# A change to a kernel

A Trainium2 kernel in raw Bass for eight cores. Each change is traced through the code before it is run; then its result is given, and at the end why.

## The inputs

The reference program's inputs, by name, type and shape, before any split over the cores:

~~~text
L0_attn_x: float32 [16, 1024, 256]
L0_attn_W_ret: float32 [256, 256]
L0_attn_b_ret: float32 [256]
L0_attn_ln1_scale: float32 [256]
L0_attn_ln1_bias: float32 [256]
L0_attn_W1: float32 [256, 1024]
L0_attn_b1: float32 [1024]
L0_attn_W2: float32 [1024, 256]
L0_attn_b2: float32 [256]
L0_attn_ln2_scale: float32 [256]
L0_attn_ln2_bias: float32 [256]
L0_ffn_W_fc: float32 [1024, 256]
L0_ffn_ln_w: float32 [1024]
L0_ffn_ln_b: float32 [1024]
L0_ffn_W_proj: float32 [256, 1024]
~~~

## The kernel

This version passes the check below. Parts that the changes do not touch are left out, as marked.

~~~python
from contextlib import ExitStack
import concourse.bass as bass
from concourse import mybir
F32 = mybir.dt.float32
F16 = mybir.dt.float16
U32 = mybir.dt.uint32
ALU = mybir.AluOpType
ACT = mybir.ActivationFunctionType
AX_X = mybir.AxisListType.X
P = 128
H = 256
F = 1024
KC = H // P
FC = F // P
TILES = 4
# ... lines 16 to 22 left out
NORM_SCALE = 2.0 ** 10
PART_SCALE = 2.0 ** 14
GATE_SCALE = 2.0 ** 6
EPS = 1e-5
COLUMNS, _next = {}, 0
for _name, _width in (("b_ret", KC), ("s1", KC), ("bias1", KC), ("b1", FC), ("ln_w", FC), ("ln_b", FC)):
    COLUMNS[_name] = (_next, _next + _width)
    _next += _width
N_COLUMNS = _next
# ... lines 32 to 46 stand in the diff
VARIANCE_AT, CENTRE_AT, OUT_AT = 1, 2, {2: (3, 4), 3: (3, 5)}
OUT_FIRST_AT = (1, 2)
PARTS_AT = 5
def preln_retention_ffn_ternary_kernel(nc, x, W_ret, W1, W2, W_fcT, W_projT, columns, b_rows, out):
    B, S, _ = x.shape
# ... lines 52 to 58 left out
    with ExitStack() as ctx:
        def sb(name, shape, dt=F32):
            return ctx.enter_context(nc.sbuf_tensor(name, shape, dt))
        def sem(name):
            return ctx.enter_context(nc.semaphore(name))
        wret_hi, wret_lo = sb("wret_hi", [P, KC, H], F16), sb("wret_lo", [P, KC, H], F16)
        w1_hi, w1_lo = sb("w1_hi", [P, KC, F], F16), sb("w1_lo", [P, KC, F], F16)
        w2_hi, w2_lo = sb("w2_hi", [P, FC, H], F16), sb("w2_lo", [P, FC, H], F16)
        qfc = sb("qfc", [P, KC, F], F16)
        qproj = sb("qproj", [P, FC, H], F16)
        wret_raw, w1_raw = sb("wret_raw", [P, KC, H]), sb("w1_raw", [P, KC, F])
        wfc_raw, wproj_raw = sb("wfc_raw", [P, KC, F]), sb("wproj_raw", [P, FC, H])
        cols = sb("cols", [P, N_COLUMNS])
        bret_half, b1_full, gate_col = sb("bret_half", [P, KC]), sb("b1_full", [P, FC]), sb("gate_col", [P, FC])
        rows = sb("rows", [P, len(ROWS), H])
        cs_row, bp_row = sb("cs_row", [P, H]), sb("bp_row", [P, H])
        def column(name):
            return cols[:, slice(*COLUMNS[name])]
        s1_row, hbias_row, b2_row, s2_row, bias2_row = (rows[:, n] for n in range(len(ROWS)))
        ident, ones = sb("ident", [P, P]), sb("ones", [P, P])
        halves = sb("halves", [P, TOK])
# ... lines 80 to 86 stand in the diff
        sq_sum, sq_all = sb("sq_sum", [P, 8]), sb("sq_all", [P, 8])
        root, pow2, ipow2, part_inv = (sb(n, [P, 8]) for n in ("root", "pow2", "ipow2", "part_inv"))
        w1_inv, w1s_total = sb("w1_inv", [P, KC]), sb("w1s_total", [P, 1])
        ret_scale, w1_scale, w2_scale, gate_back, lnb_back = (
            sb(n, [P, 1]) for n in ("ret_scale", "w1_scale", "w2_scale", "gate_back", "lnb_back"))
        lnb_scaled, rest = sb("lnb_scaled", [P, FC]), sb("rest", [P, 2 * FC])
# ... lines 93 to 106 left out
        scratch = [work[:, 4 * n:4 * n + 4].rearrange("p c n -> p (c n)") for n in range(2)]
        g_sum = [work[:, 2 * n:2 * n + 2] for n in range(2)]
        x0_of = [x0, z, x0, x0]
        x1_of = [x1[:, 0], x1[:, 1], wproj_raw[:, 0:TILES], w1_raw[:, 0].rearrange("p (t n) -> p t n", n=H)]
        x2T_second = w1_raw[:, 1].bitcast(F16).rearrange("p (h c n) -> p h c n", h=2, n=TOK)
# ... lines 112 to 114 left out
        w1_product = y[:].rearrange("p s t n -> p s (t n)")
        w2_junk = g2T_hi[:].rearrange("p c n -> p (c n)").bitcast(F32)
        VARIANCE = {"x": (NORM_SCALE ** -2, EPS * NORM_SCALE ** -2), "h": (NORM_SCALE ** -2, EPS),
                    "z": (1.0, EPS), "1": (NORM_SCALE ** -2, EPS * NORM_SCALE ** -2)}
        parts = wret_raw[:].rearrange("p c n -> p (c n)").bitcast(F16).rearrange("p (c m) -> p c m", m=P)
        part_rows = w1_raw[:, 0, 0:H]
        pick_cs, pick_bp = w1_raw[:, 0, H:H + P], w1_raw[:, 0, H + P:2 * H]
        LN = ("x", "h", "z", "1")
        bn = {n: sb(f"bn_{n}", [P, TILES, 6]) for n in LN}
        mv = {n: sb(f"mv_{n}", [P, TILES, 2]) for n in LN}
        var_eps = {n: sb(f"var_eps_{n}", [P, TILES]) for n in LN + ("g",)}
        neg_mean = {n: sb(f"neg_mean_{n}", [P, TILES]) for n in LN}
# ... lines 127 to 131 left out
        front = [ctx.enter_context(nc.psum_tensor(f"front{j}", [P, HALF], F32)) for j in range(2)]
# ... lines 133 to 136 left out
        def ring_banks(first):
            return [ring[first][:], ring[first + 1][:]]
        def transposed_to(last_x2=False):
            return [bank[:].rearrange("p t d -> p (t d)") for bank in acc] if last_x2 else [bank[:] for bank in front]
# ... lines 141 to 147 stand in the diff
        totals_ret, totals_w1, totals_w2, totals_abs = (
            sem(n) for n in ("totals_ret", "totals_w1", "totals_w2", "totals_abs"))
        dve_setup = sem("dve_setup")
        ret_scaled, w1_scaled, w2_scaled = sem("ret_scaled"), sem("w1_scaled"), sem("w2_scaled")
# ... lines 152 to 158 stand in the diff
        parts_zeroed, parts_ready, picks_ready = sem("parts_zeroed"), sem("parts_ready"), sem("picks_ready")
        part_sums, parts_copied, part_totals, ternary_rows_ready = (
            sem(n) for n in ("part_sums", "parts_copied", "part_totals", "ternary_rows_ready"))
        x_first = [sem("x_first0"), sem("x_first1")]
        x_loaded, y_stored = [sem("x_loaded0"), sem("x_loaded1")], [sem("y_stored0"), sem("y_stored1")]
        bn_done = {n: sem(f"bn_done_{n}") for n in LN}
        st_ready = {n: sem(f"st_ready_{n}") for n in LN}
        eps_added = {n: sem(f"eps_added_{n}") for n in LN + ("g",)}
        rs_done = {n: sem(f"rs_done_{n}") for n in LN + ("g",)}
        x0_ready, xbias_ready = sem("x0_ready"), sem("xbias_ready")
        x0_transposed, x0_hi, x0_lo = sem("x0_transposed"), sem("x0_hi"), sem("x0_lo")
        gates_ready, tanh_ready, scan_ready = sem("gates_ready"), sem("tanh_ready"), sem("scan_ready")
        ret_back, hs_ready = sem("ret_back"), sem("hs_ready")
        xhat_ready, hmul_done, hres_ready = sem("xhat_ready"), sem("hmul_done"), sem("hres_ready")
        xh_transposed, xh_hi, xh_lo = sem("xh_transposed"), sem("xh_hi"), sem("xh_lo")
        up1, gelu1, g1_hi, g1_lo = sem("up1"), sem("gelu1"), sem("g1_hi"), sem("g1_lo")
        down1, z_ready = sem("down1"), sem("z_ready")
        zn_done, zmul_done, z_shifted, x1_ready = (sem(n) for n in ("zn_done", "zmul_done", "z_shifted", "x1_ready"))
        x2_ready, x1b_ready, gback_ready = sem("x2_ready"), sem("x1b_ready"), sem("gback_ready")
        x2_transposed, x2_hi, x2_lo = sem("x2_transposed"), sem("x2_hi"), sem("x2_lo")
        up2, gelu2 = sem("up2"), sem("gelu2")
        g2_hi, g2_lo, squared = sem("g2_hi"), sem("g2_lo"), sem("squared")
        g_started, g_added, sq_added = sem("g_started"), sem("g_added"), sem("sq_added")
        g_totals, sq_totals, g_means, g_diff = (
            sem(n) for n in ("g_totals", "sq_totals", "g_means", "g_diff"))
        down2, centred, y_ready = sem("down2"), sem("centred"), sem("y_ready")
        x0_first = sem("x0_first")
# ... lines 186 to 190 left out
        def back_at(k):
            return BACK_SECOND_AT if k == 0 else RET_AT
# ... lines 193 to 198 left out
        def statx_at(k):
            return {0: STATX0_AT, 1: STATX1_AT}.get(k, STATX_AT)
# ... lines 201 to 211 left out
        def _(sp):
# ... lines 213 to 216 left out
            def weight(dst, src, name):
                sp.dma_start(dst, src.rearrange("(c p) d -> p c d", p=P)).then_inc(loaded[name], 16)
            for j in range(2):
                sp.dma_start(x_in[:, 0, 2 * j:2 * j + 2], tokens(x_flat, 0, 2 * j, 2)).then_inc(x_first[j], 16)
            weight(wret_raw[:], W_ret, "W_ret")
            weight(w1_raw[:], W1, "W1")
            load(1)
            weight(w2_raw, W2, "W2")
# ... lines 225 to 231 stand in the diff
                    load(k + 3)
                if runs(k - 2):
                    b = k - 2
                    step = store_tiles(b)
# ... lines 236 to 242 left out
        def _(pool):
            pool.memset(warm[:], 1.0).then_inc(constants, 1)
            pool.memset(ones[:], 1.0).then_inc(constants, 1)
            pool.memset(ident[:], 0.0).then_inc(constants, 1)
            pool.wait_ge(constants, 3)
            pool.affine_select(out=ident[:], in_=ident[:], compare_op=ALU.not_equal, fill=1.0,
                               base=0, pattern=[[-1, P]], channel_multiplier=1).then_inc(constants, 1)
# ... lines 250 to 265 stand in the diff
            def normalise(dst, src, n, done, first=0):
                for t in range(first, TILES):
                    last = pool.tensor_scalar(dst[:, t], src[:, t], neg_mean[n][:, t:t + 1],
                                              rstd[n][:, t:t + 1], ALU.add, ALU.mult)
# ... lines 270 to 287 stand in the diff
                    .then_inc(gback_ready, 1)
            def add_bias(b):
                pool.tensor_tensor(x_bias[:, b % 2], x_in[:, b % 2], over_tiles(bias2_row), ALU.add)\
                    .then_inc(xbias_ready, 1)
            def add_square(b, c):
# ... lines 293 to 296 left out
                pool.tensor_tensor(total, total, square[:, square_home(b, c)], ALU.add).then_inc(sq_added, 1)
# ... lines 298 to 300 left out
            def residual(b):
                pool.wait_ge(xhat_ready, nth(b, 1, 1))
                pool.tensor_tensor(h_res[:, b % 2], xhat[:], over_tiles(s1_row), ALU.mult).then_inc(hmul_done, 1)
                pool.wait_ge(hmul_done, nth(b, 1, 1))
                pool.tensor_tensor(h_res[:, b % 2], h_res[:, b % 2], over_tiles(hbias_row), ALU.add)\
                    .then_inc(hres_ready, 1)
            def x2_out(b):
                inverse_root("1", b)
                normalise(x2, x1_of[b], "1", x2_ready)
            def add_row(b):
# ... lines 311 to 313 left out
                pool.tensor_tensor(x1_of[b], x1_of[b], over_tiles(bp_row), ALU.add).then_inc(x1b_ready, 1)
            def pick_rows():
                pool.wait_ge(b1_ready, 1)
                for pick, base, step in ((pick_cs, P // 2 - 1, -1), (pick_bp, -P // 2, 1)):
                    pool.affine_select(out=pick, in_=ones[:], compare_op=ALU.is_ge, fill=0.0,
                                       base=base, pattern=[[0, P]], channel_multiplier=step).then_inc(picks_ready, 1)
            def z_normalised(k):
                inverse_root("z", k)
# ... lines 322 to 325 left out
            def z_to_x1(k):
                pool.wait_ge(zmul_done, k)
                pool.tensor_tensor(x1_of[k], x1_of[k], x_bias[:, k % 2], ALU.add).then_inc(x1_ready, 1)
# ... lines 329 to 363 left out
            def second_layers():
# ... lines 365 to 376 left out
                for c in range(1, squares_added(LAST) + 1):
                    add_square(LAST, c)
                    if c == 1:
                        gate_roots(2)
# ... lines 381 to 397 stand in the diff
            first_layers()
            second_layers()
        @block.scalar
        def _(act):
            act.dma_start(cols[:], columns).then_inc(loaded["cols"], 16)
            act.wait_ge(constants, 2)
            act.activation(warm_act[:], ones[:, 0:1], ACT.Gelu_apprx_tanh)
            def high_parts(b, dst, transposed, done, banks=transposed_to()):
                for m in range(KC):
                    act.wait_ge(transposed, nth(b, KC, m + 1))
                    act.activation(dst[:, m], banks[m], ACT.Copy).then_inc(done, 1)
            def gates_tanh(b):
                for m in range(KC):
# ... lines 411 to 420 stand in the diff
                raw = (wfc_raw, wproj_raw)[n]
                chunks = raw.shape[1] // 2
                flat = raw[:, half * chunks:(half + 1) * chunks].rearrange("p c d -> p (c d)")
                dst = scratch[n][:, half * F:(half + 1) * F]
                act.activation(dst, flat, ACT.Sign, bias=nthr[:, n:n + 1], scale=-1.0).then_inc(signs_done, 1)
                act.wait_ge(signs_done, 2 * n + half + 1)
                act.activation(dst, dst, ACT.Relu).then_inc(below_done[n], 1)
            def w2_high(half):
                cut = slice(half * FC // 2, (half + 1) * FC // 2)
                act.activation(w2_hi[:, cut], w2_raw[:, cut], ACT.Copy, scale=part_inv[:, S_W2:S_W2 + 1])\
                    .then_inc(w2_hi_done, 1)
            def gelu_second(b, c):
                g = ring[c % NG]
                act.wait_ge(up2, nth(b, FC, c + 1))
                act.activation(g[:], g[:], ACT.Gelu, scale=1.0 / NORM_SCALE).then_inc(gelu2, 1)
            def squares(b, c):
                if c == 0:
                    dst = g_sum[b % 2][:, 1]
                    if b >= 2:
                        act.wait_ge(sq_totals, nth(b - 2, 1, 1))
                else:
                    dst = square[:, square_home(b, c)]
                    if nth(b, FC - 1, c) > SQ:
                        act.wait_ge(sq_added, nth(b, FC - 1, c) - SQ)
                act.activation(dst, ring[c % NG][:], ACT.Square).then_inc(squared, 1)
# ... lines 446 to 449 left out
            def gelu_and_high(k, c):
# ... lines 451 to 455 left out
                act.activation(g1T_hi[:, c], g[:], ACT.Copy, scale=part_inv[:, S_GELU:S_GELU + 1])\
                    .then_inc(g1_hi, 1)
            def step(k):
                for c in range(FC):
# ... lines 460 to 465 left out
                    if k == 0 and c == TANH_SECOND_AT:
                        gates_tanh(k + 1)
                    if k == 0 and c in BELOW_AT:
                        below(*BELOW_AT[c])
# ... lines 470 to 473 left out
                for c in range(FC):
                    if k == 1:
                        second(k - 1, c)
                    if c == (XHAT_AT if k == 1 else 0) and runs(k + 1):
# ... lines 478 to 483 stand in the diff
                squares(b, c)
                if c == 0:
                    start_sum(b)
            def second_layers():
# ... lines 488 to 492 left out
            act.wait_ge(loaded["W_ret"], 16)
            act.activation(square[:, 0], wret_raw[:].rearrange("p c n -> p (c n)"), ACT.Square,
                           accum_out=sq_sum[:, S_RET:S_RET + 1]).then_inc(sums_ret, 1)
# ... lines 496 to 499 left out
            act.wait_ge(loaded["W1"], 16)
            for kc in range(KC):
                act.activation(w1_junk[:, kc], w1_raw[:, kc], ACT.Square, accum_out=w1_sq[:, kc:kc + 1])\
# ... lines 503 to 505 left out
            act.wait_ge(loaded["W2"], 16)
            act.activation(w2_junk, w2_raw.rearrange("p c n -> p (c n)"), ACT.Square,
                           accum_out=sq_sum[:, S_W2:S_W2 + 1]).then_inc(sums_w2, 1)
            high_parts(1, x0T_hi, x0_transposed, x0_hi, ring_banks(0))
            act.wait_ge(w1_scaled, 2)
# ... lines 511 to 521 stand in the diff
            second_layers()
        @block.vector
        def _(dve):
            count = [0]
            def go(instruction):
                count[0] += 1
                instruction.then_inc(dve_setup, 1)
            def settle():
                dve.wait_ge(dve_setup, count[0])
            def link(instruction):
                go(instruction)
                settle()
            def small_columns():
                dve.wait_ge(loaded["cols"], 16)
                for n, name in enumerate(("b1", "bias1", "ln_w", "ln_b")):
                    go(dve.tensor_reduce(out=small[:, n:n + 1], in_=column(name), axis=AX_X, op=ALU.max,
                                         apply_absolute_value=True))
                go(dve.tensor_tensor(s1_sq[:], column("s1"), column("s1"), ALU.mult))
                link(dve.tensor_scalar(bret_half[:], column("b_ret"), 0.5, None, ALU.mult))
                go(dve.tensor_tensor(sq_sum[:, S_B1:S_BIAS1 + 1], small[:, 0:2], small[:, 0:2], ALU.mult))
                link(dve.tensor_tensor(sq_sum[:, S_LNW:S_LNB + 1], small[:, 2:4], small[:, 2:4], ALU.mult))
            def power_roots(n, squares):
                link(dve.tensor_scalar(sq_all[:, n], squares, 2.0 ** -120, 4.0, ALU.max, ALU.mult))
                link(dve.tensor_scalar(root[:, n].bitcast(U32), sq_all[:, n].bitcast(U32), 1, 0x7F800000,
                                       ALU.logical_shift_right, ALU.bitwise_and))
                link(dve.reciprocal(ipow2[:, n], root[:, n]))
            def powers(n, done, value):
                dve.tensor_scalar(part_inv[:, n], ipow2[:, n], PART_SCALE * 2.0 ** -64, None, ALU.mult)\
                    .then_inc(done, 1)
                link(dve.tensor_scalar(pow2[:, n], root[:, n], 2.0 ** 64, None, ALU.mult))
                dve.wait_ge(done, value)
            def retention_scale():
                dve.wait_ge(totals_ret, 1)
                power_roots(slice(S_RET, S_RET + 1), ring[0][:, 0:1])
                powers(slice(S_RET, S_RET + 1), ret_scaled, 1)
                dve.tensor_scalar(ret_scale[:], pow2[:, S_RET:S_RET + 1], 0.5 / (NORM_SCALE * PART_SCALE), None,
                                  ALU.mult).then_inc(ret_scaled, 1)
            def retention_low():
                dve.wait_ge(wret_hi_done, 1)
                dve.scalar_tensor_tensor(wret_lo[:], wret_raw[:], part_inv[:, S_RET:S_RET + 1], wret_hi[:],
                                         ALU.mult, ALU.subtract).then_inc(wret_lo_done, 1)
            def w1_squares():
                dve.wait_ge(sums_w1, KC)
                link(dve.tensor_tensor(w1s_sq[:], w1_sq[:], s1_sq[:], ALU.mult))
                for n, src in ((S_W1, w1s_sq), (S_W1_RAW, w1_sq)):
                    dve.tensor_reduce(out=sq_sum[:, n:n + 1], in_=src[:], axis=AX_X, op=ALU.add)\
                        .then_inc(squares_w1, 1)
            def w1_root():
                dve.wait_ge(totals_w1, 1)
                power_roots(slice(S_W1, S_W1 + 1), ring[2][:, 0:1])
            def w1_scales():
                powers(slice(S_W1, S_W1 + 1), w1_scaled, 1)
                dve.tensor_scalar(w1_inv[:], column("s1"), part_inv[:, S_W1:S_W1 + 1], None, ALU.mult)\
                    .then_inc(w1_scaled, 1)
                link(dve.tensor_scalar(w1_scale[:], pow2[:, S_W1:S_W1 + 1], 1.0 / (NORM_SCALE * PART_SCALE), None,
                                       ALU.mult))
            def hidden_sums():
                go(dve.tensor_copy(sq_all[:, S_W1_RAW:S_BIAS1 + 1], ring[2][:, 1:4]))
                go(dve.tensor_copy(w1s_total[:], ring[2][:, 0:1]))
            def hidden_scales():
                dve.wait_ge(totals_w2, 1)
                gelu_sq = sq_all[:, S_GELU:S_GELU + 1]
                settle()
                go(dve.tensor_copy(sq_all[:, S_W2:S_LNB + 1], w2_sums))
                link(dve.tensor_tensor(gelu_sq, gelu_sq, sq_all[:, S_BIAS1:S_BIAS1 + 1], ALU.mult))
                link(dve.tensor_scalar(gelu_sq, gelu_sq, float(KC), sq_all[:, S_B1:S_B1 + 1], ALU.mult, ALU.add))
                link(dve.scalar_tensor_tensor(gelu_sq, w1s_total[:], float(H), gelu_sq, ALU.mult, ALU.add))
                power_roots(slice(S_GELU, S_LNB + 1), sq_all[:, S_GELU:S_LNB + 1])
                powers(slice(S_GELU, S_LNB + 1), w2_scaled, 1)
                dve.wait_ge(b1_products, 1)
                dve.tensor_tensor(b1_full[:], b1_sums, column("b1"), ALU.add).then_inc(b1_ready, 1)
            def thresholds():
                dve.wait_ge(totals_abs, 1)
                dve.tensor_scalar(thr[:], abs_sums_all, 0.5 / (H * F), 0.5e-6, ALU.mult, ALU.add)\
# ... lines 596 to 619 stand in the diff
                flat, flat_dst = (t[:, cut].rearrange("p c d -> p (c d)") for t in (raw, dst))
                dve.wait_ge(below_done[n], half + 1)
# ... lines 622 to 629 stand in the diff
                settle()
                for src, at, left in sources:
                    go(dve.tensor_tensor(left, src[:], parts[:, :, at], ALU.subtract))
                settle()
                for _, at, left in sources:
                    go(dve.tensor_copy(parts[:, :, at + 1], left))
                settle()
                for _, at, left in sources:
                    dve.tensor_tensor(parts[:, :, at + 2], left, parts[:, :, at + 1], ALU.subtract)\
                        .then_inc(parts_ready, 1)
            def copy_parts():
                dve.wait_ge(part_sums, 1)
                dve.tensor_copy(part_rows, front[0][:, 0:H]).then_inc(parts_copied, 1)
            def ternary_rows():
                dve.wait_ge(part_totals, 1)
# ... lines 645 to 652 stand in the diff
                for t in range(TILES):
                    last = dve.bn_aggr(mv[n][:, t], bn[n][:, t])
                last.then_inc(st_ready[n], 1)
            def moments(n, src):
                for t in range(TILES):
                    last = dve.bn_stats(bn[n][:, t], src[:, t])
                last.then_inc(bn_done[n], 1)
# ... lines 660 to 669 left out
            def normalise(b, dst, src, n, done, tiles=TILES):
                dve.wait_ge(rs_done[n], nth(b, 1, 1))
                for t in range(tiles):
                    last = dve.tensor_scalar(dst[:, t], src[:, t], mv[n][:, t, 0:1],
                                             rstd[n][:, t:t + 1], ALU.subtract, ALU.mult)
                last.then_inc(done, 1)
            def low_parts(b, dst_hi, dst_lo, hi_done, lo_done, banks=transposed_to()):
                for m in range(KC):
                    dve.wait_ge(hi_done, nth(b, KC, m + 1))
                    dve.tensor_tensor(dst_lo[:, m], banks[m], dst_hi[:, m], ALU.subtract).then_inc(lo_done, 1)
            def scan(b, chunks=range(KC)):
                for m in chunks:
                    dve.wait_ge(tanh_ready, nth(b, KC, m + 1))
                    dve.tensor_tensor_scan(ret[:, b % 2, m], halves[:], front[m][:],
                                           -2.0 if b % 2 == 0 else ret[:, 0, m, TOK - 1:TOK],
                                           ALU.mult, ALU.add).then_inc(scan_ready, 1)
            def residual_in(b):
                for j in range(2):
                    dve.wait_ge(ret_back, nth(b, 2, j + 1))
                    dve.scalar_tensor_tensor(hs[:, 2 * j:2 * j + 2].rearrange("p t d -> p (t d)"),
                                             front[j][:], NORM_SCALE / 4,
                                             x0_of[b][:, 2 * j:2 * j + 2].rearrange("p t d -> p (t d)"),
                                             ALU.mult, ALU.add).then_inc(hs_ready, 1)
                dve.wait_ge(hs_ready, nth(b, 2, 2))
                statistics("h", b, hs)
            def gate_means(b):
                dve.wait_ge(g_totals, nth(b, 1, 1))
                total = totals_of(b, 0)
                dve.tensor_scalar(neg_mean_g[:], total, -1.0 / F, None, ALU.mult).then_inc(g_means, 1)
# ... lines 699 to 706 left out
            def centre(b):
                dve.wait_ge(g_means, nth(b, 2, 2))
                dve.wait_ge(down2, nth(b, 1, 1))
                for t in range(TILES):
                    product = acc_of(b)[t // 2][:, t % 2]
                    last = dve.scalar_tensor_tensor(y[:, 0, t] if b == 0 else product, cs_row[:],
                                                    neg_mean_g[:, t:t + 1], product, ALU.mult, ALU.add)
                last.then_inc(centred, 1)
            def finish_out(b, j):
# ... lines 716 to 720 left out
                for t in (2 * j, 2 * j + 1):
                    src = y[:, 0, t] if b == 0 else acc_of(b)[t // 2][:, t % 2]
                    dve.scalar_tensor_tensor(y[:, b % 2, t], src, g_back[:, t:t + 1],
                                             x1_of[b][:, t], ALU.mult, ALU.add).then_inc(y_ready, 1)
            def add_gates(b, c):
# ... lines 726 to 731 left out
                dve.tensor_tensor(total, ring[c % NG][:], total, ALU.add).then_inc(g_added, 1)
            def low_gates(b, c):
# ... lines 734 to 737 left out
                dve.scalar_tensor_tensor(g2T_lo[:, c], ring[c % NG][:], gate_col[:, c:c + 1],
                                         g2T_hi[:, c], ALU.mult, ALU.subtract).then_inc(g2_lo, 1)
# ... lines 740 to 752 left out
            def first_normalised(k):
                x1_k = x1_of[k]
                dve.wait_ge(st_ready["z"], nth(k, 1, 1))
                for t in range(TILES):
                    last = dve.scalar_tensor_tensor(x1_k[:, t], z[:, t], mv["z"][:, t, 0:1], s2_row,
                                                    ALU.subtract, ALU.mult)
                last.then_inc(z_shifted, 1)
# ... lines 760 to 762 left out
                for t in range(TILES):
                    last = dve.scalar_tensor_tensor(x1_k[:, t], x1_k[:, t], rstd["z"][:, t:t + 1],
                                                    x_bias[:, k % 2, t], ALU.mult, ALU.add)
                last.then_inc(x1_ready, 1)
# ... lines 767 to 793 left out
            def step(k):
# ... lines 795 to 798 left out
                for c in range(FC):
                    if runs(k):
                        dve.wait_ge(g1_hi, nth(k, FC, c + 1))
                        dve.scalar_tensor_tensor(g1T_lo[:, c], ring[c % NG][:], part_inv[:, S_GELU:S_GELU + 1],
                                                 g1T_hi[:, c], ALU.mult, ALU.subtract).then_inc(g1_lo, 1)
# ... lines 804 to 844 left out
            for j in range(2):
                dve.wait_ge(x_first[j], 16)
                for t in (2 * j, 2 * j + 1):
                    last = dve.bn_stats(bn["x"][:, t], x_in[:, 0, t])
            last.then_inc(bn_done["x"], 1)
# ... lines 850 to 857 left out
            scan(0)
            w1_root()
            w1_scales()
            residual_in(0)
# ... lines 862 to 867 stand in the diff
            for k in range(BLOCKS):
                step(k)
            second_layers()
        @block.tensor
        def _(pe):
# ... lines 873 to 875 left out
            def transposes(src, done, banks=transposed_to()):
                for m in range(KC):
                    for t in range(TILES):
                        last = pe.transpose(banks[m][:, t * P:(t + 1) * P], src[:, t, m * P:(m + 1) * P], ident[:])
                    last.then_inc(done, 1)
            def over_partitions(dst, src, done):
                pe.matmul(dst, ones[:], src, start=True, stop=True).then_inc(done, 1)
            def bias_products(c0, c1):
                for c in range(c0, c1):
                    for kc in range(KC):
                        last = pe.matmul(b1_sums[:, c:c + 1], w1_raw[:, kc, c * P:(c + 1) * P],
                                         column("bias1")[:, kc:kc + 1], start=(kc == 0), stop=(kc == KC - 1))
                if c1 == FC:
                    last.then_inc(b1_products, 1)
            def products(dst, parts, first=True, last=True, **kw):
                for n, (lhsT, rhs) in enumerate(parts):
                    mm = pe.matmul(dst, lhsT, rhs, start=first and n == 0, stop=last and n == len(parts) - 1, **kw)
                return mm
            def gates(b):
                for m in range(KC):
                    for kc in range(KC):
                        if m == 0:
                            pe.wait_ge(x0_lo, nth(b, KC, kc + 1))
                        mm = products(front[m][:], ((wret_hi[:, kc, m * P:(m + 1) * P], x0T_hi[:, kc]),
                                                    (wret_hi[:, kc, m * P:(m + 1) * P], x0T_lo[:, kc]),
                                                    (wret_lo[:, kc, m * P:(m + 1) * P], x0T_hi[:, kc])),
                                      first=kc == 0, last=kc == KC - 1)
# ... lines 903 to 916 left out
                    pe.wait_ge(g_added, nth(b, FC - 1, c))
                pe.wait_ge(squared, nth(b, FC, c + 1))
                pe.wait_ge(g2_lo, nth(b, FC, c + 1))
            def up_first(k, c):
# ... lines 921 to 928 stand in the diff
                        if k == 0:
                            pe.wait_ge(w1_lo_done, kc + 1)
                    products(ring[c % NG][:], ((w1_hi[:, kc, cols_c], xhT_hi[:, kc]),
                                               (w1_lo[:, kc, cols_c], xhT_hi[:, kc])), first=kc == 0, last=False)
                for kc in range(KC):
                    if c == 0:
                        pe.wait_ge(xh_lo, nth(k, KC, kc + 1))
                    mm = products(ring[c % NG][:], ((w1_hi[:, kc, cols_c], xhT_lo[:, kc]),),
                                  first=False, last=kc == KC - 1)
                mm.then_inc(up1, 1)
            def down_first(k, c):
                pe.wait_ge(g1_lo, nth(k, FC, c + 1))
                for t in range(TILES):
                    toks = slice(t * P, (t + 1) * P)
                    mm = products(acc[t // 2][:, t % 2], ((g1T_hi[:, c, toks], w2_hi[:, c]),
                                                          (g1T_hi[:, c, toks], w2_lo[:, c]),
                                                          (g1T_lo[:, c, toks], w2_hi[:, c])),
                                  first=c == 0 and t % 2 == 0, last=c == FC - 1, skip_group_check=True)
                    if c == FC - 1 and t % 2:
                        mm.then_inc(down1, 1)
            def up_second(b, c):
# ... lines 950 to 953 left out
                if b == 0 and c == 0:
                    pe.wait_ge(ternary_done, 4)
                products(ring[c % NG][:], [
                    (qfc[:, kc, c * P:(c + 1) * P], part[:, kc])
                    for kc in range(KC) for part in x2T[b % 2]]).then_inc(up2, 1)
            def totals(b, n):
# ... lines 960 to 967 left out
                for t in range(TILES):
                    for j, part in enumerate(parts_of):
                        last = pe.matmul(totals_of(b, n)[:, t:t + 1], part[:, t * P:(t + 1) * P], ones[:, 0:1],
                                         start=(j == 0), stop=(j == len(parts_of) - 1))
                last.then_inc((g_totals, sq_totals)[n], 1)
            def down_second(b, c):
                pe.wait_ge(g2_lo, nth(b, FC, c + 1))
                for t in range(TILES):
                    toks = slice(t * P, (t + 1) * P)
                    mm = products(acc_of(b)[t // 2][:, t % 2], ((g2T_hi[:, c, toks], qproj[:, c]),
                                                          (g2T_lo[:, c, toks], qproj[:, c])),
                                  first=c == 0 and t % 2 == 0, last=c == FC - 1, skip_group_check=True)
                if c == FC - 1:
                    mm.then_inc(down2, 1)
            def part_products():
                pe.wait_ge(xh_lo, nth(2, KC, KC))
                pe.wait_ge(parts_ready, 2)
                for c in range(FC):
                    last = pe.matmul(front[0][:, 0:H], parts[:, c], qproj[:, c], start=(c == 0), stop=(c == FC - 1))
                last.then_inc(part_sums, 1)
# ... lines 988 to 992 left out
                    .then_inc(part_totals, 1)
            def starts_early(k):
                return k == 2
            def step(k):
# ... lines 997 to 1005 stand in the diff
                        if k == 0 and c == LAG:
                            pe.wait_ge(b1_ready, 1)
                            pe.wait_ge(abs_read, 1)
                        if k == 0 and (c - LAG) % (FC // 2) == 0:
# ... lines 1010 to 1028 left out
                    if k == 0 and c == FC + LAG - 1:
                        pe.wait_ge(xhat_ready, nth(1, 1, 1))
                        transposes(xhat, xh_transposed)
                    if k == 2 and c == FC + LAG - 2:
                        pe.wait_ge(x2_lo, nth(1, KC, KC))
                        pe.wait_ge(xhat_ready, nth(3, 1, 1))
# ... lines 1035 to 1041 left out
                if k == 1:
                    for c in range(early(k), FC + LAG2):
# ... lines 1044 to 1052 left out
                        if c == XHAT_AT:
                            pe.wait_ge(xhat_ready, nth(k + 1, 1, 1))
# ... lines 1055 to 1094 left out
            over_partitions(ring[0][:, 0:1], sq_sum[:, S_RET:S_RET + 1], totals_ret)
# ... lines 1096 to 1100 left out
            pe.wait_ge(wret_lo_done, 1)
            gates(0)
            pe.wait_ge(squares_w1, 2)
            over_partitions(ring[2][:, 0:4], sq_sum[:, S_W1:S_BIAS1 + 1], totals_w1)
            pe.wait_ge(loaded["W1"], 16)
            pe.wait_ge(loaded["cols"], 16)
            bias_products(0, BIAS_FIRST)
# ... lines 1108 to 1123 stand in the diff
CORES = 8
AS_THEY_ARE = ("L0_attn_W_ret", "L0_attn_W1", "L0_attn_W2")
TRANSPOSED = ("L0_ffn_W_fc", "L0_ffn_W_proj")
AS_COLUMNS = ("L0_attn_b_ret", "L0_attn_ln1_scale", "L0_attn_ln1_bias", "L0_attn_b1", "L0_ffn_ln_w", "L0_ffn_ln_b")
AS_ROWS = ("L0_attn_ln1_scale", "L0_attn_ln1_bias", "L0_attn_b2", "L0_attn_ln2_scale", "L0_attn_ln2_bias")
def kernel(**inputs):
# ... lines 1130 to 1138 left out
    shared["rows"] = np.concatenate([np.asarray(inputs[name]) for name in AS_ROWS])
# ... lines 1140 to 1147 left out
~~~

## The check

Each version is built for the chip and then run in the instruction-level simulator with its race detector on. The run must end, and the outputs must be finite and agree with the reference within bounds. A version can fail by a data race, a semaphore race, a deadlock, NaN or inf, wrong values, a read of memory that it has not written, or a refusal by the build. The simulator fills memory that was never written with NaN and refuses most reads of bytes that still belong to an earlier tile.

## Change 1, to the kernel above

~~~diff
--- before.py
+++ after.py
@@ -32,15 +32,16 @@
 ROWS = ("s1", "bias1", "b2", "s2", "bias2")
 S_RET, S_W1, S_W1_RAW, S_B1, S_BIAS1, S_W2, S_LNW, S_LNB = range(8)
 S_GELU = S_W1_RAW
+W1_FIRST = slice(0, F // 4)
+W1_REST = (slice(F // 4, F // 2), slice(F // 2, F))
 X0T_AT, GATES_AT, STAT1_AT, RET_AT, X2T_AT = 1, 3, 2, 5, 6
 STATX_AT = 2
 XHAT_AT = 2
-TANH_SECOND_AT, SCAN_SECOND_AT, BACK_SECOND_AT, STATX0_AT = 1, 1, 3, 6
-ABS_TOTALS_AT = 1
+TANH_SECOND_AT, SCAN_SECOND_AT, BACK_SECOND_AT, STATX0_AT = 1, 1, 3, 7
 X1_FIRST_AT, STAT1_FIRST_AT, STATX1_AT, X2T_FIRST_AT = 1, 2, 7, 7
 STAT1_LATE_AT = 5
 BIAS_FIRST = 2
-BELOW_AT = {2: (0, 0), 3: (0, 1), 5: (1, 0), 6: (1, 1)}
+BELOW_AT = {3: (0, 0), 4: (0, 1), 5: (1, 0), 6: (1, 1)}
 BY_VECTOR = 3
 STATZ_FIRST_AT, STATZ_LAST_AT, STAT1_LAST_AT = 1, 0, 3
 X2T_SECOND_AT = {1: 3, 2: 6}
@@ -80,7 +81,7 @@
         expo = sb("expo", [P, TILES])
         warm = sb("warm", [P, TOK], F16)
         warm_act = sb("warm_act", [P, 1])
-        abs_sum = sb("abs_sum", [P, 2])
+        abs_sum = sb("abs_sum", [P, 3])
         thr, nthr = sb("thr", [P, 2]), sb("nthr", [P, 2])
         small = sb("small", [P, 4])
         s1_sq, w1_sq, w1s_sq = sb("s1_sq", [P, KC]), sb("w1_sq", [P, KC]), sb("w1s_sq", [P, KC])
@@ -141,7 +142,7 @@
         def totals_of(b, n):
             return (acc[n][:, 0] if b == LAST - 1 else front[n])[:, 0:TILES]
         b1_sums, w2_sums, abs_sums_all = acc[1][:, 0, 0:FC], acc[1][:, 0, FC:FC + 3], acc[0][:, 0, 0:2]
-        loaded = {n: sem(f"loaded_{n}") for n in ("W_ret", "W1", "W2", "W_fc", "W_proj", "cols", "rows")}
+        loaded = {n: sem(f"loaded_{n}") for n in ("W_ret", "W1", "W2", "W_fc", "W_proj0", "W_proj1", "cols", "rows")}
         constants = sem("constants")
         sums_ret, sums_w1, sums_w2, sums_abs = (sem(n) for n in ("sums_ret", "sums_w1", "sums_w2", "sums_abs"))
         squares_w1 = sem("squares_w1")
@@ -152,7 +153,8 @@
         b1_products, b1_ready = sem("b1_products"), sem("b1_ready")
         wret_hi_done, w1_hi_done, w2_hi_done = sem("wret_hi_done"), sem("w1_hi_done"), sem("w2_hi_done")
         wret_lo_done, w1_lo_done, w2_lo_done = sem("wret_lo_done"), sem("w1_lo_done"), sem("w2_lo_done")
-        w1_product_done = sem("w1_product_done")
+        w1_product_done, w1_lo_rest = sem("w1_product_done"), sem("w1_lo_rest")
+        scales_done = sem("scales_done")
         rows_ready, abs_read, ternary_done = sem("rows_ready"), sem("abs_read"), sem("ternary_done")
         nthr_ready, signs_done = sem("nthr_ready"), sem("signs_done")
         below_done = [sem("below_done0"), sem("below_done1")]
@@ -225,7 +227,9 @@
             weight(wfc_raw[:], W_fcT, "W_fc")
             sp.dma_start(rows[:].rearrange("p n d -> p (n d)"), b_rows.partition_broadcast(P))\
                 .then_inc(loaded["rows"], 16)
-            weight(wproj_raw[:], W_projT, "W_proj")
+            for half in range(2):
+                weight(wproj_raw[:, half * FC // 2:(half + 1) * FC // 2],
+                       W_projT[half * F // 2:(half + 1) * F // 2, :], f"W_proj{half}")
             for k in range(-1, BLOCKS + 2):
                 if runs(k + 3) and runs(k + 1):
                     sp.wait_ge(xbias_ready, nth(k + 1, 1, 1))
@@ -250,16 +254,17 @@
             pool.memset(expo[:], -0.5).then_inc(constants, 1)
             pool.memset(halves[:], 0.5).then_inc(constants, 1)
             pool.wait_ge(constants, 6)
-            def inverse_root(n, b):
+            def inverse_root(n, b, negated=True):
                 if n == "g":
                     pool.wait_ge(g_diff, nth(b, 1, 1))
                     pool.tensor_scalar(var_eps[n][:], mean_sq[:], EPS, EPS, ALU.add, ALU.max)\
                         .then_inc(eps_added[n], 1)
                 else:
                     pool.wait_ge(st_ready[n], nth(b, 1, 1))
-                    pool.tensor_scalar(var_eps[n][:], mv[n][:, :, 1], *VARIANCE[n], ALU.mult, ALU.add)
-                    pool.tensor_scalar(neg_mean[n][:], mv[n][:, :, 0], -1.0, None, ALU.mult)\
-                        .then_inc(eps_added[n], 1)
+                    last = pool.tensor_scalar(var_eps[n][:], mv[n][:, :, 1], *VARIANCE[n], ALU.mult, ALU.add)
+                    if negated:
+                        last = pool.tensor_scalar(neg_mean[n][:], mv[n][:, :, 0], -1.0, None, ALU.mult)
+                    last.then_inc(eps_added[n], 1)
                 pool.wait_ge(eps_added[n], nth(b, 1, 1))
                 pool.tensor_tensor(rstd[n][:], var_eps[n][:], expo[:], ALU.pow).then_inc(rs_done[n], 1)
                 pool.wait_ge(rs_done[n], nth(b, 1, 1))
@@ -270,18 +275,32 @@
                 last.then_inc(done, 1)
             def over_tiles(row):
                 return row[:, None, :].to_broadcast([P, TILES, H])
-            def w1_scaled_half(half):
-                cut = slice(half * F // 2, (half + 1) * F // 2)
-                for kc in range(KC):
-                    pool.tensor_scalar(w1_product[:, kc, cut], w1_raw[:, kc, cut], w1_inv[:, kc:kc + 1], None,
-                                       ALU.mult).then_inc(w1_product_done, 1)
-            def w1_low(half):
-                cut = slice(half * F // 2, (half + 1) * F // 2)
-                pool.wait_ge(w1_product_done, KC * (half + 1))
+            def w1_scaled_part(part, kc):
+                pool.tensor_scalar(w1_product[:, kc, W1_REST[part]], w1_raw[:, kc, W1_REST[part]],
+                                   w1_inv[:, kc:kc + 1], None, ALU.mult).then_inc(w1_product_done, 1)
+            def w1_low(part):
+                cut = W1_REST[part]
+                pool.wait_ge(w1_product_done, KC * (part + 1))
                 for kc in range(KC):
                     pool.wait_ge(w1_hi_done, kc + 1)
                     pool.tensor_tensor(w1_lo[:, kc, cut], w1_product[:, kc, cut], w1_hi[:, kc, cut], ALU.subtract)\
-                        .then_inc(w1_lo_done, 1)
+                        .then_inc(w1_lo_rest, 1)
+            def output_scales():
+                pool.wait_ge(b1_ready, 1)
+                pool.wait_ge(loaded["cols"], 16)
+                pool.tensor_scalar(w2_scale[:], pow2[:, S_W2:S_W2 + 1], pow2[:, S_GELU:S_GELU + 1],
+                                   PART_SCALE ** -2, ALU.mult, ALU.mult).then_inc(scales_done, 1)
+                pool.tensor_scalar(gate_back[:], pow2[:, S_LNW:S_LNW + 1], 1.0 / GATE_SCALE, None, ALU.mult)\
+                    .then_inc(scales_done, 1)
+                pool.tensor_scalar(lnb_back[:], pow2[:, S_LNB:S_LNB + 1], 1.0 / GATE_SCALE, None, ALU.mult)\
+                    .then_inc(scales_done, 1)
+                for dst, name, at in ((gate_col, "ln_w", S_LNW), (lnb_scaled, "ln_b", S_LNB)):
+                    pool.tensor_scalar(dst[:], column(name), ipow2[:, at:at + 1], GATE_SCALE * 2.0 ** -64,
+                                       ALU.mult, ALU.mult).then_inc(scales_done, 1)
+            def bias_rows():
+                pool.wait_ge(loaded["rows"], 16)
+                pool.tensor_scalar(s1_row, s1_row, 1.0 / NORM_SCALE, None, ALU.mult).then_inc(rows_ready, 1)
+                pool.tensor_tensor(hbias_row, hbias_row, b2_row, ALU.add).then_inc(rows_ready, 1)
             def gate_roots(b):
                 inverse_root("g", b)
                 pool.tensor_scalar(g_back[:], rstd["g"][:], gate_back[:, 0:1], None, ALU.mult)\
@@ -381,17 +400,21 @@
                 gate_roots(LAST)
             inverse_root("x", 0)
             normalise(x0, x_in[:, 0], "x", x0_ready, BY_VECTOR)
+            pool.wait_ge(wret_lo_done, 1)
+            pool.memset(parts, 0.0).then_inc(parts_zeroed, 1)
             next_x(1)
             pool.wait_ge(w1_scaled, 2)
             pool.wait_ge(sums_w1, KC)
-            w1_scaled_half(0)
-            inverse_root("h", 0)
-            pool.wait_ge(xhat_ready, 1)
+            for kc in range(KC):
+                w1_scaled_part(0, kc)
+            w1_scaled_part(1, 0)
+            inverse_root("h", 0, negated=False)
+            pool.wait_ge(b1_ready, 1)
             w1_low(0)
-            w1_scaled_half(1)
+            w1_scaled_part(1, 1)
             w1_low(1)
-            pool.wait_ge(ternary_done, 2)
-            pool.wait_ge(loaded["rows"], 16)
+            output_scales()
+            bias_rows()
             add_bias(0)
             pool.wait_ge(rows_ready, 2)
             residual(0)
@@ -411,10 +434,15 @@
                     act.wait_ge(gates_ready, nth(b, KC, m + 1))
                     act.activation(front[m][:], front[m][:], ACT.Tanh, bias=bret_half[:, m:m + 1],
                                    scale=ret_scale[:, 0:1]).then_inc(tanh_ready, 1)
-            def abs_sums(n):
-                act.wait_ge(loaded[("W_fc", "W_proj")[n]], 16)
-                act.activation(scratch[n], (wfc_raw, wproj_raw)[n][:].rearrange("p c d -> p (c d)"), ACT.Abs,
-                               accum_out=abs_sum[:, n:n + 1]).then_inc(sums_abs, 1)
+            def abs_sums():
+                act.wait_ge(loaded["W_fc"], 16)
+                act.activation(scratch[0], wfc_raw[:].rearrange("p c d -> p (c d)"), ACT.Abs,
+                               accum_out=abs_sum[:, 0:1]).then_inc(sums_abs, 1)
+                for half in range(2):
+                    act.wait_ge(loaded[f"W_proj{half}"], 16)
+                    act.activation(scratch[1][:, half * F:(half + 1) * F],
+                                   wproj_raw[:, half * FC // 2:(half + 1) * FC // 2].rearrange("p c d -> p (c d)"),
+                                   ACT.Abs, accum_out=abs_sum[:, 1 + half:2 + half]).then_inc(sums_abs, 1)
             def below(n, half):
                 if (n, half) == (0, 0):
                     act.wait_ge(nthr_ready, 1)
@@ -478,6 +506,8 @@
                         high_parts(k + 1, xhT_hi, xh_transposed, xh_hi)
             def second(b, c):
                 gelu_second(b, c)
+                if b == 0 and c == 0:
+                    act.wait_ge(scales_done, 5)
                 act.wait_ge(gelu2, nth(b, FC, c + 1))
                 act.activation(g2T_hi[:, c], ring[c % NG][:], ACT.Copy, scale=gate_col[:, c:c + 1])\
                     .then_inc(g2_hi, 1)
@@ -511,11 +541,10 @@
             for kc in range(KC):
                 act.activation(w1_hi[:, kc], w1_raw[:, kc], ACT.Copy, scale=w1_inv[:, kc:kc + 1])\
                     .then_inc(w1_hi_done, 1)
-            abs_sums(0)
+            abs_sums()
             high_parts(0, xhT_hi, xh_transposed, xh_hi, ring_banks(2))
             act.wait_ge(w2_scaled, 1)
             w2_high(0)
-            abs_sums(1)
             act.wait_ge(b1_ready, 1)
             for k in range(BLOCKS):
                 step(k)
@@ -596,24 +625,16 @@
                     .then_inc(abs_read, 1)
                 dve.wait_ge(abs_read, 1)
                 dve.tensor_scalar(nthr[:], thr[:], -1.0, None, ALU.mult).then_inc(nthr_ready, 1)
-            def w2_scales():
-                go(dve.tensor_scalar(gate_back[:], pow2[:, S_LNW:S_LNW + 1], 1.0 / GATE_SCALE, None, ALU.mult))
-                go(dve.tensor_scalar(lnb_back[:], pow2[:, S_LNB:S_LNB + 1], 1.0 / GATE_SCALE, None, ALU.mult))
-                go(dve.tensor_scalar(gate_col[:], column("ln_w"), ipow2[:, S_LNW:S_LNW + 1],
-                                     GATE_SCALE * 2.0 ** -64, ALU.mult, ALU.mult))
-                go(dve.tensor_scalar(lnb_scaled[:], column("ln_b"), ipow2[:, S_LNB:S_LNB + 1],
-                                     GATE_SCALE * 2.0 ** -64, ALU.mult, ALU.mult))
-                link(dve.tensor_scalar(w2_scale[:], pow2[:, S_W2:S_W2 + 1], pow2[:, S_GELU:S_GELU + 1],
-                                       PART_SCALE ** -2, ALU.mult, ALU.mult))
+            def w1_low():
+                for kc in range(KC):
+                    dve.wait_ge(w1_hi_done, kc + 1)
+                    dve.scalar_tensor_tensor(w1_lo[:, kc, W1_FIRST], w1_raw[:, kc, W1_FIRST], w1_inv[:, kc:kc + 1],
+                                             w1_hi[:, kc, W1_FIRST], ALU.mult, ALU.subtract).then_inc(w1_lo_done, 1)
             def w2_low(half):
                 dve.wait_ge(w2_hi_done, half + 1)
                 cut = slice(half * FC // 2, (half + 1) * FC // 2)
                 dve.scalar_tensor_tensor(w2_lo[:, cut], w2_raw[:, cut], part_inv[:, S_W2:S_W2 + 1], w2_hi[:, cut],
                                          ALU.mult, ALU.subtract).then_inc(w2_lo_done, 1)
-            def bias_rows():
-                dve.wait_ge(loaded["rows"], 16)
-                dve.tensor_scalar(s1_row, s1_row, 1.0 / NORM_SCALE, None, ALU.mult).then_inc(rows_ready, 1)
-                dve.tensor_tensor(hbias_row, hbias_row, b2_row, ALU.add).then_inc(rows_ready, 1)
             def ternary(n, half):
                 raw, dst = ((wfc_raw, qfc), (wproj_raw, qproj))[n]
                 cut = slice(half * raw.shape[1] // 2, (half + 1) * raw.shape[1] // 2)
@@ -622,8 +643,8 @@
                 dve.scalar_tensor_tensor(flat_dst, flat, thr[:, n:n + 1], scratch[n][:, half * F:(half + 1) * F],
                                          ALU.is_gt, ALU.subtract).then_inc(ternary_done, 1)
             def three_parts():
-                dve.memset(parts, 0.0).then_inc(parts_zeroed, 1)
                 dve.wait_ge(parts_zeroed, 1)
+                dve.wait_ge(scales_done, 5)
                 sources = [(src, n * P // 2, rest[:, n * FC:(n + 1) * FC]) for n, src in enumerate((gate_col, lnb_scaled))]
                 for src, at, _ in sources:
                     go(dve.tensor_copy(parts[:, :, at], src[:]))
@@ -645,8 +666,8 @@
                 dve.tensor_copy(cs_row[:], front[1][:, 0:H]).then_inc(ternary_rows_ready, 1)
                 dve.tensor_scalar(bp_row[:], front[1][:, H:2 * H], lnb_back[:, 0:1], None, ALU.mult)\
                     .then_inc(ternary_rows_ready, 1)
-            setup_parts = {(0, 0): [thresholds, w2_scales, lambda: w2_low(1), bias_rows], (0, 1): [three_parts],
-                           (0, 2): [lambda: ternary(0, 0)], (0, 3): [lambda: ternary(0, 1)],
+            setup_parts = {(0, 0): [thresholds], (0, 2): [lambda: w2_low(1)], (0, 4): [three_parts],
+                           (0, 5): [lambda: ternary(0, 0)], (0, 6): [lambda: ternary(0, 1)],
                            (1, 4): [lambda: ternary(1, 0)], (1, 6): [lambda: ternary(1, 1)]}
             def aggregate(n, b):
                 dve.wait_ge(bn_done[n], nth(b, 1, 1))
@@ -862,6 +883,7 @@
             low_parts(1, x0T_hi, x0T_lo, x0_hi, x0_lo, ring_banks(0))
             hidden_sums()
             normalise(0, xhat, hs, "h", xhat_ready)
+            w1_low()
             hidden_scales()
             low_parts(0, xhT_hi, xhT_lo, xh_hi, xh_lo, ring_banks(2))
             w2_low(0)
@@ -921,8 +943,9 @@
                 cols_c = slice(c * P, (c + 1) * P)
                 if c < NG and k == 2:
                     gates_read(k - 2, c + NG)
-                if k == 0 and c == FC // 2:
-                    pe.wait_ge(w1_lo_done, 2 * KC)
+                for part in range(2):
+                    if k == 0 and c == W1_REST[part].start // P:
+                        pe.wait_ge(w1_lo_rest, KC * (part + 1))
                 for kc in range(KC):
                     if c == 0:
                         pe.wait_ge(xh_hi, nth(k, KC, kc + 1))
@@ -997,9 +1020,6 @@
                 for c in range(FC + LAG):
                     if c < FC and runs(k) and not (c < EARLY1 and starts_early(k)):
                         up_first(k, c)
-                    if k == 0 and c == ABS_TOTALS_AT:
-                        pe.wait_ge(sums_abs, 2)
-                        over_partitions(abs_sums_all, abs_sum[:], totals_abs)
                     if c >= LAG and runs(k):
                         if c == LAG and k == 2:
                             pe.wait_ge(centred, nth(k - 2, 1, 1))
@@ -1108,16 +1128,20 @@
             retention_back(0)
             pe.wait_ge(x0_ready, 2)
             transposes(x0_of[1], x0_transposed, ring_banks(0))
+            pe.wait_ge(sums_w2, 1)
+            over_partitions(w2_sums, sq_sum[:, S_W2:S_LNB + 1], totals_w2)
             for c in range(BIAS_FIRST, FC, 3):
                 keep_warm(WARM_RET)
                 bias_products(c, c + 3)
-            pe.wait_ge(sums_w2, 1)
-            over_partitions(w2_sums, sq_sum[:, S_W2:S_LNB + 1], totals_w2)
             keep_warm(WARM_SUMS)
             gates(1)
             pe.wait_ge(xhat_ready, 1)
             transposes(xhat, xh_transposed, ring_banks(2))
             keep_warm(WARM_XHAT)
+            pe.wait_ge(sums_abs, 3)
+            pe.matmul(abs_sums_all[:, 0:1], ones[:], abs_sum[:, 0:1], start=True, stop=True)
+            pe.matmul(abs_sums_all[:, 1:2], ones[:], abs_sum[:, 1:2], start=True, stop=False)
+            pe.matmul(abs_sums_all[:, 1:2], ones[:], abs_sum[:, 2:3], start=False, stop=True).then_inc(totals_abs, 1)
             for k in range(BLOCKS):
                 step(k)
             second_layers()
~~~

### Trace

1. The diff, hunk by hunk.
 - Constants: `W1_FIRST` is columns 0:256, `W1_REST` is 256:512 and 512:1024. `STATX0_AT` becomes 7, `BELOW_AT` is re-timed, and `ABS_TOTALS_AT` goes.
 - `abs_sum` widens to `[P, 3]`. `W_proj` loads in two halves on two semaphores. New semaphores are `w1_lo_rest` and `scales_done`.
 - Pool: `inverse_root` gets `negated`, W1 parts replace halves, and `output_scales`, `bias_rows` and the memset of `parts` arrive. The waits on `xhat_ready` and `ternary_done` before `add_bias(0)` go.
 - Scalar: all absolute sums precede `high_parts(0, xhT_hi...)`, and `second(0, 0)` waits for `scales_done`.
 - Vector: it computes `w1_lo` columns 0:256, loses the scales and rows, and its `setup_parts` are re-timed.
 - Tensor: W1 waits are per part, `totals_w2` moves before the remaining bias products, and the absolute totals become three matmuls before the steps.

2. Does `w1_lo` cover all columns before use? Chunks c=0,1 read columns 0:256, produced by Vector with `w1_lo_done` reaching 2. At c=2 Tensor waits `w1_lo_rest >= 2`, covering 256:512. At c=4 it waits for 4, covering 512:1024. Pool makes exactly 2+2 increments. `W1_REST[part].start // P` gives 2 and 4, so the waits meet the first reads.

3. Does Pool subtract a finished product? Before `w1_low(0)` it issues part 0 for kc=0,1 and part 1 for kc=0, so `w1_product_done` may reach 3. The increments come from one FIFO engine, and `>= 2` needs both part 0 products. Part 1 waits for 4. Each subtraction also waits `w1_hi_done >= kc + 1`. Vector's version waits on that semaphore too, and Scalar had waited for W1 and for `w1_scaled >= 2`, which orders `w1_inv` as well.

4. Can `pool.wait_ge(b1_ready, 1)` close a cycle? Vector needs `rs_done["h"]`, which Pool gives before this wait. Vector's `w1_low` needs only Scalar. `hidden_scales` needs `totals_w2` and `b1_products`. Tensor reaches those after `x0_ready >= 2`, supplied by the earlier `next_x(1)`. Nothing in that chain needs a later Pool instruction, so no cycle forms here.

5. Is the memset of `parts` early? It aliases `wret_raw`. Pool waits `wret_lo_done`, whose producer waited `wret_hi_done`, and Scalar's square came before that on its queue. `three_parts` waits `parts_zeroed` and `scales_done >= 5`. The five increments in `output_scales` are three scale writes and two loop trips, so 5 is exact.

6. Absolute sums: scratch[1] halves are 0:1024 and 1024:2048, and each raw half is 4*256 = 1024 elements. `sums_abs` reaches 3. The first matmul finishes column 0. The second clears the bank's bits and starts column 1, and the third accumulates there. Column 0 keeps its data because only bits are cleared. `abs_read` still precedes the first down product into `acc[0]`.

7. Is there a cycle through `BELOW_AT`? Scalar at c=3 needs `nthr_ready` from Vector's setup (0,0), which needs `totals_abs`, issued before Tensor's steps. Vector's ternary at c=5 needs Scalar's c=3 work, and c=6 needs c=4. These close. `neg_mean["h"]` is skipped for block 0 only, and Vector normalises `xhat` from `mv`.

8. Which waits left with the Pool change? Formerly `ternary_done >= 2` and Vector's `rows_ready` put `add_bias(0)` and `residual(0)` after Vector's `w2_low(1)`. Now `w2_low(1)` runs at c=2 and Pool's own `rows_ready` gives no such order. `w2_raw` is passed without `[:]`, which suggests a view, but its home is in a left-out line. Whether it overlaps `x_bias` or `h_res` is not decided here.

9. The moved `totals_w2`: `b1_sums` is `acc[1][:, 0, 0:FC]` and `w2_sums` is `acc[1][:, 0, FC:FC + 3]`. With 256 fp32 per half, both lie in one 2 KiB bank, all partitions. Clearing bits is harmless, since bias columns 0 and 1 are complete and later columns start their own groups.

10. Is Vector's read of that bank apart from Tensor's writes? Tensor now issues `over_partitions(w2_sums, ..., totals_w2)`, then `bias_products(2, 5)` and `bias_products(5, 8)`, with `b1_products` after the last. Vector does `wait_ge(totals_w2, 1)`, `settle()`, then `tensor_copy(..., w2_sums)`. Its wait for `b1_products` comes only after the copy, the roots and the powers. Formerly `totals_w2` followed every bias product, so its wait covered the bank.

11. Does another chain order that copy after the bias products? `low_parts(1, ...)` needs `x0_transposed`, signalled before the moved total. `normalise` needs Pool's root. `w1_low` needs Scalar's high parts. None depends on Tensor beyond the moved total, and `gates(1)` is not awaited there. Vector's copy and Tensor's six remaining columns are therefore unordered on `acc[1]`. The bytes are disjoint, but the Trainium skill's PSUM page says a TensorE write and a VectorE read collide on the same bank and quadrant whichever columns they touch, and asks for a guard by bank.

12. How sure is a report? Vector has a long stretch before the copy, so the accesses may not overlap in time; a detector judging by dependencies would still see an unordered pair, while one judging only bytes or actual cycles would not. Values would come out right.

13. `s2_row` on Vector: the direct wait on `loaded["rows"]` is gone. `z` uses `h_res`, and `hres_ready` follows Pool's wait for the rows, but Vector's wait for it is in left-out lines. `w2_scale` is covered by `scales_done` at setup (0,4), before block 0's down products end.

14. Weighing: no cycle, missing write or wrong sum was found. The strongest fault is the unordered read of `w2_sums` against `bias_products` in bank `acc[1]`. The lost Pool ordering behind `w2_low(1)` is a second possible race. The forecast is a data race in the form of a bank conflict, with real doubt because the bytes are disjoint and the overlap is possible rather than certain.

Verdict before the run: it fails with a data race (chance of passing: 40 in 100).

### Result

The version failed with a data race.

~~~text
PsumBankConflict: PSUM bank conflict (core 0): DVE READ(acc1) and the earlier PE WRITE(acc1) both use PSUM bank 1, partitions 0-31, and nothing orders them: the earlier instruction is PE instruction #62 and engine DVE is only synchronized with PE instructions through #46.
Prior Instruction I-1627 :  PE Matmult out=[dt.float32@acc1_set+7:[[512, 128], [1, 1]]] in=[dt.float32@cols_set+5:[[30, 128], [1, 1]], dt.float32@w1_raw_set+1920:[[2048, 128], [1, 128]]] start_tensor_calc=False stop_tensor_calc=True tile_size=(128, 128) tile_position=(0, 0)  update:S[b1_products]++1
Current Instruction I-962 : DVE TensorCopy wait:S[dve_setup]>=20 out=[dt.float32@sq_all_set+5:[[8, 128], [1, 3]]] in=[dt.float32@acc1_set+8:[[512, 128], [1, 3]]]  update:S[dve_setup]++1
~~~

## Trying a fix

Steps 10 and 11 found this. I-1627 (acc1+7, `b1_products`) is the kc=1 matmul of bias column 7; I-962 is Vector's copy of `w2_sums` from acc1+8. Waiting for `b1_products` before the copy supplies the bank guard and keeps the earlier `totals_w2`.

~~~diff
--- before.py
+++ after.py
@@ -610,4 +610,5 @@
             def hidden_scales():
                 dve.wait_ge(totals_w2, 1)
+                dve.wait_ge(b1_products, 1)
                 gelu_sq = sq_all[:, S_GELU:S_GELU + 1]
                 settle()
@@ -618,5 +619,4 @@
                 power_roots(slice(S_GELU, S_LNB + 1), sq_all[:, S_GELU:S_LNB + 1])
                 powers(slice(S_GELU, S_LNB + 1), w2_scaled, 1)
-                dve.wait_ge(b1_products, 1)
                 dve.tensor_tensor(b1_full[:], b1_sums, column("b1"), ALU.add).then_inc(b1_ready, 1)
             def thresholds():
~~~

`b1_products` rises with the last bias matmul, so the copy and the later read of `b1_sums` both follow every Tensor write in that bank; the next ones wait for `b1_ready`. No count changes. Tensor's printed path to `b1_products` needs nothing after `hidden_scales`, so no cycle is expected. The main doubt is a second race that the first hid: Pool's `add_bias(0)` and `residual(0)` lost their order behind `w2_low(1)` and the ternary work, and the buffers' homes are left out. Chance of passing: 77 in 100.

The patched version passed the check.

The pass confirms that ordering the copy after `b1_products` closes the reported conflict and that the check finds no second race behind it; the patched version was not run on a chip. The patch cures the fault. It gives up the overlap of Vector's copy, roots and powers with the last bias products. Putting `w2_sums` in another bank could keep that overlap, if a free one exists.

## Why change 1 failed

The deciding rule is in the message and in the Trainium skill's PSUM page: a TensorE write and a VectorE read must not meet in one bank and quadrant, whichever columns they touch. Before the change, `totals_w2` was issued after every `bias_products`, and matmuls complete in program order, so its wait covered the bank. On a chip an overlap in time raises `PSUM_COLLISION` and the read mostly returns wrong data.

The trace in hindsight. Steps 10 and 11 decided it, with step 9 placing both ranges in one bank. One step is false: step 12, "Values would come out right". That holds only if the two accesses never overlap in time, which nothing ensures; in a real collision disjoint bytes do not protect the values on a chip. The result settles step 12's doubt: the checker reports an unordered bank pair although the bytes differ. Steps 8 and 13 rested on left-out lines. The patched version keeps the Pool order questioned in step 8 and passes, so the check finds no race there.

To carry over. When a matmul that signals a semaphore is moved ahead of other matmuls into the same PSUM bank, check that each VectorE or ScalarE access released by that semaphore is still ordered against the matmuls that now follow it, where both touch the same 32-partition quadrant. Either side may wait for the other, and disjoint columns do not remove the need.
